# A change to a kernel

A Trainium2 kernel in raw Bass. Each change is traced through the code before it is run; then its result is given, and at the end why.

## The inputs

From the reference program:

~~~python
kernel_name = 'mk_vit_tower_cls_d4_tok_img768_r4_821ad7'
~~~

The reference program's inputs, by name, type and shape:

~~~text
x: float32 [32, 3, 112, 112]
cls_tok: float32 [1, 1, 192]
L0_tok_ln_weight: float32 [3840]
L0_tok_ln_bias: float32 [3840]
L0_tok_proj_weight: float32 [192, 3840]
L0_tok_proj_bias: float32 [192]
L0_attn_A_log: float32 [192, 16]
L0_attn_D_param: float32 [192]
L0_attn_W_bc: float32 [192, 32]
L0_attn_W_dt: float32 [192, 48]
L0_attn_W_dtp: float32 [48, 192]
L0_attn_b_dt: float32 [192]
L0_attn_rms_scale: float32 [192]
L0_ffn_enc_w: float32 [192, 64]
L0_ffn_enc_b: float32 [64]
L0_ffn_sw_w: float32 [64, 8]
L0_ffn_sw_b: float32 [8]
L0_ffn_w1: float32 [8, 192, 64]
L0_ffn_b1: float32 [8, 64]
L0_ffn_w2: float32 [8, 64, 192]
L0_ffn_b2: float32 [8, 192]
L1_attn_Wq: float32 [192, 192]
L1_attn_bq: float32 [192]
L1_attn_Wk: float32 [192, 192]
L1_attn_bk: float32 [192]
L1_attn_Wv: float32 [192, 192]
L1_attn_bv: float32 [192]
L1_ffn_ln1_g: float32 [192]
L1_ffn_ln1_b: float32 [192]
L1_ffn_qkv_w: float32 [576, 192]
L1_ffn_proj_w: float32 [192, 192]
L1_ffn_proj_b: float32 [192]
L1_ffn_ln2_g: float32 [192]
L1_ffn_ln2_b: float32 [192]
L1_ffn_gate_w: float32 [8, 192]
L1_ffn_gate_b: float32 [8]
L1_ffn_w1: float32 [8, 768, 192]
L1_ffn_b1: float32 [8, 768]
L1_ffn_w2: float32 [8, 192, 768]
L1_ffn_b2: float32 [8, 192]
L2_attn_Wq: float32 [192, 192]
L2_attn_bq: float32 [192]
L2_attn_Wkv: float32 [192, 384]
L2_attn_bkv: float32 [384]
L2_attn_Wproj: float32 [192, 192]
L2_attn_bproj: float32 [192]
L2_attn_scale: float32 [1, 12, 1, 1]
L2_ffn_w_router: float32 [192, 8]
L2_ffn_wi: float32 [8, 192, 768]
L2_ffn_wo: float32 [8, 768, 192]
L3_attn_g_mamba: float32 [192]
L3_attn_w_in: float32 [192, 768]
L3_attn_conv_w: float32 [384, 4]
L3_attn_conv_b: float32 [384]
L3_attn_w_xproj: float32 [384, 33]
L3_attn_w_dt: float32 [1, 384]
L3_attn_b_dt: float32 [384]
L3_attn_A_log: float32 [384, 16]
L3_attn_D_skip: float32 [384]
L3_attn_w_out: float32 [384, 192]
L3_attn_g_moe: float32 [192]
L3_attn_w_router: float32 [192, 8]
L3_attn_g_exp: float32 [8, 192]
L3_attn_w1: float32 [8, 192, 768]
L3_attn_w3: float32 [8, 192, 768]
L3_attn_w2: float32 [8, 768, 192]
L3_ffn_router_w: float32 [16, 192]
L3_ffn_w1: float32 [16, 768, 192]
L3_ffn_v1: float32 [16, 768, 192]
L3_ffn_w2: float32 [16, 192, 768]
~~~

## The kernel

This version passes the check below. Parts that the changes do not touch are left out, as marked.

~~~python
import math
from contextlib import ExitStack, contextmanager
import numpy as np
import concourse.bass as bass
from concourse import mybir
F32 = mybir.dt.float32
BF16 = mybir.dt.bfloat16
ALU = mybir.AluOpType
ACT = mybir.ActivationFunctionType
AX = mybir.AxisListType
IMAGES, SEQ, DIM = 32, 50, 192
TOKENS = IMAGES * SEQ
# ... lines 13 to 23 left out
HIDDEN = 768
# ... lines 25 to 27 left out
        self.engine, self.sem, self.done, self.offset = engine, sem, 0, None
# ... lines 29 to 38 left out
class Tower:
    def __init__(self, nc, stack, args, where):
# ... lines 41 to 44 left out
        self.xT = sb("xT", [HALF + 1, 2, TOKENS + 2 * TILE])
        self.bank = [stack.enter_context(nc.psum_tensor(f"bank{i}", [128, 512], F32)) for i in range(8)]
# ... lines 47 to 53 left out
        for name, (at, shape) in where.items():
# ... lines 55 to 58 left out
    def sem(self, name, lasting=False):
        self.sems += 1
        stack = self.stack if lasting else self.new
        sem = stack.enter_context(self.nc.semaphore(f"{name}_{self.sems}"))
# ... lines 63 to 83 left out
def embed(t):
    nc = t.nc
    DEPTH = 4
    with ExitStack() as st:
# ... lines 88 to 107 left out
        with t.block() as block:
            @block.sync
            def _(sp):
# ... lines 111 to 115 left out
                for n in range(TILES):
# ... lines 117 to 124 left out
                    if n >= DEPTH and n % 2 and part < CONST_PARTS:
                        at = slice(width * part // CONST_PARTS, width * (part + 1) // CONST_PARTS)
# ... lines 127 to 129 left out
            def _(dve):
                one = Steps(dve, step)
                nc.vector.memset(onesr[:], 1.0).then_inc(ones_done, 1)
                one(nc.vector.memset(t.xT[:, :, TOKENS:], 0.0))
                one(nc.vector.memset(t.xT[HALF:HALF + 1, :, :], 1.0))
# ... lines 135 to 155 left out
                def variance(g):
                    at = slice(DEPTH * g, DEPTH * (g + 1))
# ... lines 158 to 160 left out
                def scale(g):
                    at = slice(DEPTH * g, DEPTH * (g + 1))
# ... lines 163 to 176 left out
            def _(act):
                nc.scalar.preload_act_table(ACT.Sqrt)
                def root(g):
                    at = slice(DEPTH * g, DEPTH * (g + 1))
# ... lines 181 to 217 left out
def normalise(t, src, eps, *, keep=None, centred=True, gain=None, bias=None, feature_major=True):
    nc = t.nc
    DEPTH = 4
    with ExitStack() as st:
# ... lines 222 to 229 left out
        with t.block() as block:
# ... lines 231 to 272 left out
            def _(act):
                act.wait_ge(var_done, 1)
                nc.scalar.activation(sd[:, 1, :], sd[:, 0, :], ACT.Sqrt).then_inc(root_done, 1)
                if feature_major:
                    act.sem_inc(copied, DEPTH)
                    with act.Fori(0, TILES // DEPTH) as i:
                        for u in range(DEPTH):
# ... lines 280 to 282 left out
                            if gain is None:
                                act.sem_inc(t.passed, 1)
                                nc.scalar.activation(t.xT[0:HALF, :, at], from_psum, ACT.Identity).then_inc(copied, 1)
                            else:
                                for k in range(2):
                                    act.sem_inc(t.passed, 1)
                                    last = nc.scalar.activation(
                                        t.xT[0:HALF, k:k + 1, at], from_psum[:, k:k + 1, :], ACT.Identity,
# ... lines 291 to 304 left out
def softplus(t, z):
# ... lines 306 to 309 left out
    with ExitStack() as st:
# ... lines 311 to 313 left out
        with t.block() as block:
            @block.scalar
            def _(act):
                def exponential(c):
                    act.wait_ge(out_done, c + 1)
                    at = slice(SPAN * c, SPAN * (c + 1))
# ... lines 320 to 586 left out
def layer0_mixer(t):
    nc, w = t.nc, t.w
    normalise(t, t.h, 1e-5)
    with ExitStack() as st:
# ... lines 591 to 595 left out
        mult, low_done, up, biased, coef_done = t.sem("mult"), t.sem("low_done"), t.sem("up"), t.sem("biased"), t.sem("coef_done")
        with t.block() as block:
            @block.tensor
            def _(pe):
                pe.sem_inc(low_done, 1)
                pe.sem_inc(biased, 1)
                with pe.Fori(0, CHUNKS) as c:
                    at = bass.ds(CHUNK * c, CHUNK)
                    pe.wait_ge(low_done, 2 * c + 1)
                    for k in range(2):
                        nc.tensor.matmul(t.bank[0][0:2 * STATES, 0:CHUNK], w["L0_W_bc"][:, k, :], t.xT[0:HALF, k, at],
                                         start=(k == 0), stop=(k == 1))
                    for k in range(2):
                        last = nc.tensor.matmul(t.bank[1][0:RANK, 0:CHUNK], w["L0_W_dt"][:, k, :], t.xT[0:HALF, k, at],
# ... lines 610 to 639 left out
        with ExitStack() as inner:
# ... lines 641 to 644 left out
            with t.block() as block:
# ... lines 646 to 669 left out
                def _(dve):
                    for k in range(2):
                        xk = t.xT[0:HALF, k, 0:TOKENS].rearrange("p (b t) -> p b t", t=SEQ)
# ... lines 673 to 692 left out
        scan(t, u, rate, coef, bc, t.xT, w["L0_D"], y, bilinear=True)
        add_back(t, y, t.h)
def route(t, lhs, gate, experts, picks, masks=None, weights=None, total=None, probs=None):
    nc = t.nc
    size = [TILE, TILES, experts]
    with ExitStack() as st:
# ... lines 699 to 703 left out
        first = t.w["first"][0:TILE, 0:experts].unsqueeze(1).to_broadcast(size)
        with t.block() as block:
# ... lines 706 to 717 left out
            def _(dve):
# ... lines 719 to 723 left out
                for j in range(picks):
# ... lines 725 to 729 left out
                    one(nc.vector.tensor_tensor(eq[:], eq[:], first, ALU.mult))
# ... lines 731 to 764 left out
def layer0_ffn(t):
    nc, w = t.nc, t.w
    normalise(t, t.h, 1e-5)
    with ExitStack() as st:
# ... lines 769 to 775 left out
        with t.block() as block:
# ... lines 777 to 780 left out
            def _(pe):
                for c in range(CHUNKS):
                    at = slice(CHUNK * c, CHUNK * (c + 1))
                    nc.tensor.matmul(t.bank[c][0:L0_CODE, 0:CHUNK], w["L0_enc"][:, 0, :], t.xT[:, 0, at], start=True, stop=False)
                    nc.tensor.matmul(t.bank[c][0:L0_CODE, 0:CHUNK], w["L0_enc"][0:HALF, 1, :], t.xT[0:HALF, 1, at],
# ... lines 786 to 803 left out
        with t.block() as block:
            @block.tensor
            def _(pe):
                pe.sem_inc(down, 4)
                with pe.Fori(0, CHUNKS) as c:
                    at = bass.ds(CHUNK * c, CHUNK)
                    pe.wait_ge(act_done, c * G + G)
                    for m in range(G):
                        for k in range(2):
                            last = nc.tensor.matmul(t.bank[m][:, 0:CHUNK], w["L0_w1"][:, k, 128 * m:128 * (m + 1)],
                                                    t.xT[0:HALF, k, at], start=(k == 0), stop=(k == 1))
# ... lines 815 to 853 left out
def layer1_mixer(t):
    nc, w = t.nc, t.w
    normalise(t, t.h, 1e-5)
    with ExitStack() as st:
# ... lines 858 to 869 left out
        with t.block() as block:
            @block.gpsimd
            def _(pool):
                with pool.Fori(0, TILES // 2) as i:
                    for u in range(2):
                        pool.wait_ge(projected, 2 * i + u + 1)
                        pool.sem_inc(t.passed, 1)
                        nc.gpsimd.tensor_copy(x[:, u], t.xT[:, :, bass.ds(TILE * (2 * i + u), TILE)]).then_inc(staged, 1)
# ... lines 878 to 947 left out
def heads_attention(t, wqkv, wproj, dst, unit):
    nc, w = t.nc, t.w
    GROUPS = HEADS // 4
    with ExitStack() as st:
# ... lines 952 to 971 left out
        with t.block() as block:
            @block.gpsimd
            def _(pool):
                nc.gpsimd.memset(wide[:], 0.0).then_inc(zeroed, 1)
                def stage(n, v):
                    nc.gpsimd.tensor_copy(x[:, v], t.xT[:, :, bass.ds(TILE * n, TILE)]).then_inc(staged, 1)
# ... lines 978 to 993 left out
            def _(pe):
# ... lines 995 to 997 left out
                def project(v):
                    for bank, lo, hi in ((bankQ, 0, 2 * DIM), (bankV, 2 * DIM, 3 * DIM)):
                        nc.tensor.matmul(bank[0:TILE, 0:hi - lo], x[:, v, 0, :], wqkv[:, 0, lo:hi], start=True, stop=False)
                        last = nc.tensor.matmul(bank[0:TILE, 0:hi - lo], x[0:HALF, v, 1, :], wqkv[0:HALF, 1, lo:hi],
# ... lines 1002 to 1009 left out
                def score(v):
                    for g in range(GROUPS):
                        for j in range(4):
                            rows = slice(32 * j, 32 * j + HEAD)
# ... lines 1014 to 1027 left out
                with pe.Fori(0, TILES // 2) as i:
                    for u in range(2):
# ... lines 1030 to 1048 left out
                        for g in range(GROUPS):
                            pe.wait_ge(pT_done, 3 * n + 3 + g + 1)
                            for j in range(4):
                                head = slice(HEAD * (4 * g + j), HEAD * (4 * g + j + 1))
# ... lines 1053 to 1067 left out
            def _(act):
# ... lines 1069 to 1080 left out
                def take_qkT(n, v):
                    act.wait_ge(turned, n + 1)
                    for half in range(2):
                        last = nc.scalar.activation(qkT[:, v, GROUPS * half:GROUPS * (half + 1), :],
                                                    bankT[half][:, 0:GROUPS * TILE].rearrange("p (g n) -> p g n", g=GROUPS),
# ... lines 1086 to 1162 left out
                        nc.vector.reciprocal(red[:, u, 2, :], red[:, u, 1, :]).then_inc(step, 1)
                        highest(n + 1, 1 - u)
                        lengths(n + 2, u)
                        take_qk(n + 2, u)
                        dve.wait_ge(step, 2 * n + 2)
                        dve.wait_ge(weighed, n + 2)
                        nc.vector.tensor_tensor(a[:, u, :].rearrange("p (h e) -> p h e", e=HEAD),
                                                bankO[0:TILE, 0:DIM].rearrange("p (h e) -> p h e", e=HEAD),
                                                red[:, u, 2, :].unsqueeze(2).to_broadcast([TILE, HEADS, HEAD]),
                                                ALU.mult).then_inc(a_done, 1)
                        dve.wait_ge(projected, n + 4)
                        take_v(u)
                        dve.wait_ge(out_done, n + 1)
                        tile = dst[:, bass.ds(n, 1), :]
                        nc.vector.tensor_tensor(tile, tile, bankO[0:TILE, 0:DIM].unsqueeze(1), ALU.add).then_inc(added, 1)
BLOCK = 256
SUBS = BLOCK // 128
REST = DIM - 128
LINE = DIM + REST
def block_count(experts, picks):
    return (TOKENS * picks + experts * (BLOCK - 1)) // BLOCK
MOST_BLOCKS = block_count(16, 4)
MOST_OF_ONE = -(-TOKENS // BLOCK)
SPARE = SUBS * 128
ROUND = float(3 << 22)
def zero_spare(t):
    nc = t.nc
    with ExitStack() as st:
        zeros = t.sbuf("zeros", [128, SUBS, DIM], st)
        zeros_done, zeroed = t.sem("zeros_done"), t.sem("zeroed")
        with t.block() as block:
            @block.gpsimd
            def _(pool):
                nc.gpsimd.memset(zeros[:], 0.0).then_inc(zeros_done, 1)
            @block.sync
            def _(sp):
                sp.wait_ge(zeros_done, 1)
                sp.dma_start(t.sums[TOKENS:TOKENS + SPARE].rearrange("(s p) d -> p s d", p=128), zeros[:]).then_inc(zeroed, 16)
                sp.wait_ge(zeroed, 16)
def experts(t, name, src, dst, masks, share, count, func, gated, norm=None, own_gain=False, out=None):
    nc, w = t.nc, t.w
    K, E, B, M = len(masks), count, block_count(count, len(masks)), HIDDEN // 128
    NQ, PAIRS, KT = SUBS * B, M // 2, 4 * len(masks)
    packed = t.args[f"{name}_packed"]
    WIDTH = packed.shape[2]
    REST_AT = HIDDEN * (2 if gated else 1)
    DOWN_AT = REST_AT + (HIDDEN if gated else HIDDEN // 2)
    EXTRA_AT = DOWN_AT + M * DIM
    ROW = LINE + E
    table = t.tables[E]
    U32 = mybir.dt.uint32
    with ExitStack() as st:
        taken = t.sbuf("taken_by", [TILE, TILES, E], st)
        counts, upto, keep = (t.sbuf(n, [128, E, TILES], st) for n in ("counts", "upto", "keep"))
        more = t.sbuf("more", [128, E, MOST_OF_ONE], st)
        blocks, end, ones = (t.sbuf(n, [128, E], st) for n in ("blocks", "end", "ones"))
        over = t.sbuf("over", [128, B + 1, E], st)
        owner = t.sbuf("owner", [128, B + 1], st)
        owner_row = t.sbuf("owner_row", [128, B + 1], st, U32)
        own = t.sbuf("own", [128, B + 1, E], st)
        part = t.sbuf("part", [TILE, TILES, E], st)
        slot, column, lane = (t.sbuf(n, [TILE, TILES, K], st) for n in ("slot_of", "column_of", "lane_of"))
        in_lane = t.sbuf("in_lane", [TILE, TILES * K, 128], st, BF16)
        in_column = t.sbuf("in_column", [TILE, TILES * K, NQ], st, BF16)
        numbers = t.sbuf("numbers", [TILE, TILES * K, 2, NQ], st, BF16)
        ids, token, pad = t.sbuf("ids", [128, 2, NQ], st), t.sbuf("token", [128, NQ], st), t.sbuf("pad", [128, NQ], st)
        take, put = (t.sbuf(n, [128, NQ], st, U32) for n in ("take", "put"))
        wt = t.sbuf("wt", [128, 2, WIDTH], st)
        x = t.sbuf("xblock", [128, 2, SUBS, ROW], st)
        xT = t.sbuf("xTblock", [128, 2, 2, BLOCK], st)
        hid = t.sbuf("hid", [128, M, BLOCK], st)
        sa = t.sbuf("sa", [128, 2, 2 * BLOCK], st)
        y = t.sbuf("yblock", [128, 2, SUBS, DIM], st)
        shares, gate = t.sbuf("shares", [128, 2, SUBS, E], st), t.sbuf("gate", [128, 2, SUBS], st)
        tables_in, back_in = t.sem("tables_in"), t.sem("back_in")
        taken_done, ranked, step = t.sem("taken_done"), t.sem("ranked"), t.sem("step")
        owner_done, column_done, lane_done = t.sem("owner_done"), t.sem("column_done"), t.sem("lane_done")
        numbers_done, inverted, put_done = t.sem("numbers_done"), t.sem("inverted"), t.sem("put_done")
        x_in = [t.sem("x_in_even", lasting=True), t.sem("x_in_odd", lasting=True)]
        added = [t.sem("added_even", lasting=True), t.sem("added_odd", lasting=True)]
# ... lines 1243 to 1249 stand in the diff
            @block.sync
            def _(sp):
                rows = lambda ap: ap.rearrange("(t p) d -> p t d", p=TILE)
                sp.dma_start(rows(table[:, 0:DIM]), src[:]).then_inc(tables_in, 16)
                sp.dma_start(rows(table[:, DIM:LINE]), src[:, :, 128:DIM]).then_inc(tables_in, 16)
                sp.dma_start(rows(table[:, LINE:ROW]), share[:]).then_inc(tables_in, 16)
                sp.dma_start(rows(t.sums[0:TOKENS]), dst[:]).then_inc(tables_in, 16)
                def load(b, v):
                    expert = sp.value_load(owner_row[0:1, b], min_val=0, max_val=E - 1)
                    sp.dma_start(wt[:, v], packed[bass.ds(expert, 1)].rearrange("a p m -> p (a m)")).then_inc(loaded[v], 16)
                sp.wait_ge(owner_done, 1)
                for v in range(2):
                    load(slice(v, v + 1), v)
                with sp.Fori(0, B // 2 - 1) as i:
                    for v in range(2):
                        sp.wait_ge(down, (2 * i + v) * M + 2 * M)
                        load(bass.ds(2 * i + v + 2, 1), v)
                if own_gain:
                    sp.wait_ge(down, (B - 2) * M + 2 * M)
                    sp.dma_start(wt[:, 0, EXTRA_AT:WIDTH], packed[0, :, EXTRA_AT:WIDTH]).then_inc(loaded[0], 16)
                for v in range(2):
                    sp.wait_ge(added[v], 16 * SUBS * (B // 2))
                if out is None:
                    sp.dma_start(dst[:], rows(t.sums[0:TOKENS])).then_inc(back_in, 16)
                else:
                    whole = lambda ap: ap.rearrange("t d -> (t d)").rearrange("(p n) -> p n", p=128)
                    sp.dma_start(whole(out), whole(t.sums[0:TOKENS])).then_inc(back_in, 16)
                sp.wait_ge(back_in, 16)
            @block.gpsimd
            def _(pool):
                def gather(b):
                    for s in range(SUBS):
                        q = SUBS * (b % B) + s
                        nc.gpsimd.indirect_dma_start(x[:, b % 2, s, :], None, table, bass.IndirectOffsetOnAxis(take[:, q:q + 1], 0)
                                                     ).then_inc(x_in[b % 2], 16)
                def scatter(b):
                    for s in range(SUBS):
                        q = SUBS * b + s
                        nc.gpsimd.indirect_dma_start(t.sums, bass.IndirectOffsetOnAxis(put[:, q:q + 1], 0), y[:, b % 2, s, :], None,
                                                     compute_op=ALU.add).then_inc(added[b % 2], 16)
                pool.wait_ge(tables_in, 64)
                pool.wait_ge(put_done, 1)
                gather(0)
                gather(1)
                for b in range(B):
                    if b + 2 <= B:
                        pool.wait_ge(turned, b + 1)
                        pool.wait_ge(gate_done, b + 1)
                        gather(b + 2)
                    pool.wait_ge(y_done, b + 2)
                    if b:
                        pool.wait_ge(added[(b - 1) % 2], 16 * SUBS * ((b - 1) // 2 + 1))
                        pool.sem_inc(y_free, 1)
                    scatter(b)
                pool.wait_ge(x_in[B % 2], 16 * SUBS * (B // 2 + 1))
            @block.tensor
            def _(pe):
                pe.wait_ge(taken_done, 1)
                nc.tensor.matmul(rank, w["before"], flat(taken[:]), start=True, stop=True)
                nc.tensor.matmul(total, w["all"], flat(taken[:]), start=True, stop=True).then_inc(ranked, 1)
                for n in range(TILES * K):
                    if n % KT == 0:
                        pe.wait_ge(lane_done, n // KT + 1)
                        pe.wait_ge(numbers_done, n // KT + 1)
                    last = nc.tensor.matmul(found, in_lane[:, n, :], numbers[:, n].rearrange("p a q -> p (a q)"),
                                            start=(n == 0), stop=(n == TILES * K - 1))
                last.then_inc(inverted, 1)
                def turn_(v):
                    for s in range(SUBS):
                        for k in range(2):
                            last = nc.tensor.transpose(bankX[:, BLOCK * k + 128 * s:BLOCK * k + 128 * (s + 1)],
                                                       x[:, v, s, 128 * k:128 * (k + 1)], w["ident"])
                    last.then_inc(turned, 1)
                pe.wait_ge(x_in[0], 16 * SUBS)
                turn_(0)
                with pe.Fori(0, B // 2) as i:
                    for v in range(2):
                        b = 2 * i + v
# ... lines 1328 to 1350 stand in the diff
                            if p == 0:
                                pe.wait_ge(y_done, b + 1)
                            for m in (2 * p, 2 * p + 1):
                                for s in range(SUBS):
                                    last = nc.tensor.matmul(bankY[s][:, 0:DIM], hid[:, m, 128 * s:128 * (s + 1)],
                                                            wt[:, v, DOWN_AT + DIM * m:DOWN_AT + DIM * (m + 1)],
                                                            start=(m == 0), stop=(m == M - 1))
                                last.then_inc(down, 1)
                        up(0)
                        up(1)
                        down_(0)
                        up(2)
                        down_(1)
                        pe.wait_ge(x_in[1 - v], 16 * SUBS * (i + 1 + v))
                        turn_(1 - v)
                        down_(2)
            @block.scalar
            def _(act):
                for g in range(TILES // 4):
                    at = slice(KT * g, KT * (g + 1))
                    act.wait_ge(column_done, g + 1)
                    nc.scalar.activation(numbers[:, at, 0, :], in_column[:, at, :], ACT.Identity, scale=w["number"][0:TILE, :])
                    for i in range(4 * g, 4 * g + 4):
                        at = slice(K * i, K * (i + 1))
                        last = nc.scalar.activation(numbers[:, at, 1, :], in_column[:, at, :], ACT.Identity, scale=float(i))
                    last.then_inc(numbers_done, 1)
                def take_xT(v, b):
                    act.wait_ge(turned, b + 1)
                    if own_gain:
                        scale, shift = [wt[:, v, EXTRA_AT + k:EXTRA_AT + k + 1] for k in range(2)], [0.0, 0.0]
                    elif norm is not None:
                        scale, shift = [norm[:, k:k + 1] for k in range(2)], [norm[:, 2 + k:3 + k] for k in range(2)]
                    else:
                        nc.scalar.activation(xT[:, v].rearrange("p k n -> p (k n)"), bankX[:], ACT.Identity).then_inc(xT_done, 1)
                        return
                    for k in range(2):
                        last = nc.scalar.activation(xT[:, v, k, :], bankX[:, BLOCK * k:BLOCK * (k + 1)], ACT.Identity,
                                                    scale=scale[k], bias=shift[k])
                    last.then_inc(xT_done, 1)
                if not gated:
                    act.sem_inc(hid_done, 2)
                if own_gain:
                    act.wait_ge(loaded[0], 16)
                take_xT(0, 0)
                with act.Fori(0, B // 2) as i:
# ... lines 1396 to 1410 stand in the diff
                            act.wait_ge(loaded[1 - v], 16 * i + (16 if v == 0 else 32))
                        take_xT(1 - v, b + 1)
            @block.vector
            def _(dve):
                one = Steps(dve, step)
                for j in range(1, K):
                    one(nc.vector.tensor_tensor(taken[:], taken[:] if j > 1 else masks[0][:], masks[j][:], ALU.add))
                nc.vector.memset(ones[:], 1.0).then_inc(taken_done, 1)
                one(nc.vector.memset(keep[:], 1.0))
                one(nc.vector.memset(keep[:, :, 0:1], 0.0))
                dve.wait_ge(ranked, 1)
                one(nc.vector.tensor_copy(counts[:], total.rearrange("p (i e) -> p e i", e=E)))
                one(nc.vector.tensor_tensor_scan(flat(upto[:]), flat(keep[:]), flat(counts[:]), 0.0, ALU.mult, ALU.add))
                one(nc.vector.tensor_tensor(more[:], upto[:, :, TILES - 1:TILES].to_broadcast([128, E, MOST_OF_ONE]),
                                            w["full"].unsqueeze(1).to_broadcast([128, E, MOST_OF_ONE]), ALU.is_gt))
                one(nc.vector.tensor_reduce(blocks[:], more[:], AX.X, ALU.add))
                one(nc.vector.tensor_tensor_scan(end[:], ones[:], blocks[:], 0.0, ALU.mult, ALU.add))
                one(nc.vector.tensor_tensor(over[:], w["count"][:, 0:B + 1].unsqueeze(2).to_broadcast([128, B + 1, E]),
                                            end[:].unsqueeze(1).to_broadcast([128, B + 1, E]), ALU.is_ge))
                one(nc.vector.tensor_reduce(owner[:], over[:], AX.X, ALU.add))
                one(nc.vector.tensor_scalar(owner[:], owner[:], float(E - 1), None, ALU.min))
                nc.vector.tensor_copy(owner_row[:], owner[:]).then_inc(owner_done, 1)
                one(nc.vector.tensor_tensor(own[:], w["count"][:, 0:E].unsqueeze(1).to_broadcast([128, B + 1, E]),
                                            owner[:].unsqueeze(2).to_broadcast([128, B + 1, E]), ALU.is_equal))
                one(nc.vector.tensor_tensor(blocks[:], end[:], blocks[:], ALU.subtract))
                one(nc.vector.tensor_tensor(upto[:], upto[:], counts[:], ALU.subtract))
                one(nc.vector.scalar_tensor_tensor(upto[:], blocks[:].unsqueeze(2).to_broadcast([128, E, TILES]), float(BLOCK),
                                                   upto[:], ALU.mult, ALU.add))
                one(nc.vector.tensor_tensor(taken[:], upto[0:TILE].rearrange("p e i -> p i e"),
                                            rank.rearrange("p (i e) -> p i e", e=E), ALU.add))
                for j in range(K):
                    one(nc.vector.tensor_tensor(part[:], taken[:], masks[j][:], ALU.mult))
                    one(nc.vector.tensor_reduce(slot[:, :, j], part[:], AX.X, ALU.add))
                one(nc.vector.tensor_scalar(column[:], slot[:], 1.0 / 128, 1.0 / 512 - 0.5, ALU.mult, ALU.add))
                one(nc.vector.tensor_scalar(column[:], column[:], ROUND, None, ALU.add))
                one(nc.vector.tensor_scalar(column[:], column[:], -ROUND, None, ALU.add))
                one(nc.vector.scalar_tensor_tensor(flat(lane[:]), flat(column[:]), -128.0, flat(slot[:]), ALU.mult, ALU.add))
                for g in range(TILES // 4):
                    at = slice(KT * g, KT * (g + 1))
                    for dst_, of, n, done in ((in_column, column, NQ, column_done), (in_lane, lane, 128, lane_done)):
                        nc.vector.tensor_tensor(dst_[:, at, :], w["count"][0:TILE, 0:n].unsqueeze(1).to_broadcast([TILE, KT, n]),
                                                flat(of[:])[:, at].unsqueeze(2).to_broadcast([TILE, KT, n]), ALU.is_equal).then_inc(done, 1)
                dve.wait_ge(inverted, 1)
                one(nc.vector.tensor_copy(flat(ids[:]), found))
                one(nc.vector.scalar_tensor_tensor(token[:], ids[:, 1, :], float(TILE), ids[:, 0, :], ALU.mult, ALU.add))
                one(nc.vector.tensor_scalar(pad[:], token[:], 0.0, None, ALU.is_equal))
                one(nc.vector.tensor_tensor(pad[:], pad[:], w["spare"][:, 0:NQ], ALU.mult))
                nc.vector.tensor_scalar(take[:], token[:], -1.0, 0.0, ALU.add, ALU.max)
                nc.vector.scalar_tensor_tensor(put[:], token[:], -1.0, pad[:], ALU.add, ALU.add).then_inc(put_done, 1)
                dve.sem_inc(down, M)
                dve.sem_inc(y_done, 1)
                dve.sem_inc(y_free, 2)
                if gated:
                    dve.sem_inc(hid_done, 2)
                dve.wait_ge(x_in[0], 16 * SUBS)
                nc.vector.tensor_tensor(shares[:, 0], x[:, 0, :, LINE:ROW], own[:, 0:1, :].to_broadcast([128, SUBS, E]),
                                        ALU.mult).then_inc(shared, 1)
                dve.wait_ge(shared, 1)
                nc.vector.tensor_reduce(gate[:, 0, :], shares[:, 0], AX.X, ALU.add).then_inc(gate_done, 1)
                with dve.Fori(0, B // 2) as i:
                    for v in range(2):
# ... lines 1472 to 1482 stand in the diff
                                                own[:, bass.ds(b + 1, 1), :].to_broadcast([128, SUBS, E]), ALU.mult).then_inc(shared, 1)
                        dve.wait_ge(shared, b + 2)
                        nc.vector.tensor_reduce(gate[:, 1 - v, :], shares[:, 1 - v], AX.X, ALU.add).then_inc(gate_done, 1)
                        dve.wait_ge(down, b * M + 2 * M)
                        dve.wait_ge(y_free, b + 1)
                        dve.wait_ge(gate_done, b + 1)
                        for s in range(SUBS):
                            last = nc.vector.tensor_scalar(y[:, v, s, :], bankY[s][:, 0:DIM], gate[:, v, s:s + 1], None, ALU.mult)
                        last.then_inc(y_done, 1)
def gates(t, w, rows):
    return [w[0:rows, 0, :], w[0:HALF, 1, :]]
def xT_tile(t, rows):
    return lambda i, k: t.xT[0:rows if k == 0 else HALF, k, TILE * i:TILE * (i + 1)]
def add_into(t, dst, src):
    nc = t.nc
    done = t.sem("added_into")
    with t.block() as block:
        @block.vector
        def _(dve):
            nc.vector.tensor_tensor(flat(dst[:]), flat(dst[:]), flat(src[:]), ALU.add).then_inc(done, 1)
def layer1_ffn(t):
    w = t.w
    normalise(t, t.h, 1e-5, keep=t.x, feature_major=False)
    normalise(t, t.x, 1e-5, gain=w["L1_ln1_g"], bias=w["L1_ln1_b"])
    heads_attention(t, w["L1_qkv"], w["L1_proj"], t.x, unit=False)
    add_into(t, t.h, t.x)
    normalise(t, t.x, 1e-5, keep=t.x, gain=w["L1_ln2_g"], bias=w["L1_ln2_b"])
    with ExitStack() as st:
        share = t.sbuf("share8", [TILE, TILES, 8], st)
        shareT = t.sbuf("shareT", [8, 1, TOKENS], st)
        picked = [t.sbuf(f"pick{j}", [TILE, TILES, 8], st) for j in range(2)]
        route(t, xT_tile(t, HALF + 1), gates(t, w["L1_gate"], HALF + 1), 8, 2, masks=picked, weights=share)
        turn(t, share, shareT[:, 0, :])
        add_back(t, shareT, t.h, lambda g, i: w["L1_b2"][:, g, :])
        experts(t, "L1", t.x, t.h, picked, share, 8, ACT.Gelu, gated=False, norm=w["L1_ln2"])
def layer2_mixer(t):
    normalise(t, t.h, 1e-5)
    heads_attention(t, t.w["L2_qkv"], t.w["L2_proj"], t.h, unit=True)
GROUPS2, SLOTS2, CAPACITY = 8, 64, 62
PAIRS2 = GROUPS2 // 2
L2_EXPERTS = 8
def layer2_ffn(t):
    nc, w = t.nc, t.w
    E, M = L2_EXPERTS, HIDDEN // 128
    size = [TILE, TILES, E]
    normalise(t, t.h, 1e-5, keep=t.x)
    with ExitStack() as st:
        combine = t.sbuf("combine", [128, E // 2, TOKENS], st)
        taken = t.sbuf("taken", [HALF, 2, E, GROUPS2, SLOTS2], st)
        with ExitStack() as inner:
            m = [t.sbuf(f"choice{j}", size, inner) for j in range(2)]
            prob, chosen, slot, part = (t.sbuf(n, size, inner) for n in ("prob", "chosen", "slot", "part"))
            total = t.sbuf("total", [TILE, TILES], inner)
            route(t, xT_tile(t, HALF), gates(t, w["L2_gate"], HALF), E, 2, masks=m, total=total, probs=prob)
            ranked, step, slots_done = t.sem("ranked"), t.sem("step"), t.sem("slots_done")
            with t.block() as block:
                view = lambda x, par: x[:].rearrange("p (g a) e -> p g a e", a=2)[:, :, par, :]
                rank = lambda b: t.bank[b][0:TILE, 0:GROUPS2 * E]
                @block.tensor
                def _(pe):
                    for j in range(2):
                        for par in range(2):
                            ahead = [(0, 0), (0, 1), (1, 0), (1, 1)][0:2 * j + par]
                            terms = [(w["before"], view(m[j], par))] + [(w["all"], view(m[a], b)) for a, b in ahead]
                            for n, (lhs, rhs) in enumerate(terms):
                                last = nc.tensor.matmul(rank(2 * j + par).rearrange("p (g e) -> p g e", e=E), lhs[:, 0:TILE], rhs,
                                                        start=(n == 0), stop=(n == len(terms) - 1))
                    last.then_inc(ranked, 1)
                @block.vector
                def _(dve):
                    one = Steps(dve, step)
                    one(nc.vector.tensor_tensor(chosen[:], m[0][:], m[1][:], ALU.add))
                    one(nc.vector.tensor_tensor(prob[:], prob[:], chosen[:], ALU.mult))
                    dve.wait_ge(ranked, 1)
                    for j in range(2):
                        for par in range(2):
                            one(nc.vector.tensor_tensor(view((slot, part)[j], par), view(m[j], par),
                                                        rank(2 * j + par).rearrange("p (g e) -> p g e", e=E), ALU.mult))
                    one(nc.vector.tensor_tensor(slot[:], slot[:], part[:], ALU.add))
                    one(nc.vector.tensor_tensor(slot[:], slot[:], chosen[:], ALU.add))
# ... lines 1563 to 1565 left out
            gated = t.sbuf("gated", [TILE, 2, E, SLOTS2], inner)
# ... lines 1567 to 1569 left out
            with t.block() as block:
                @block.vector
                def _(dve):
                    with dve.Fori(0, GROUPS2) as g:
# ... lines 1574 to 1580 left out
                        for u in range(2):
                            at = bass.ds(2 * g + u, 1)
                            dve.wait_ge(hot_done, 2 * g + u + 1)
                            nc.vector.tensor_tensor(
                                gated[:, u], hot[:, u],
# ... lines 1586 to 1593 left out
                def _(pe):
                    pe.sem_inc(filled, 1)
                    pe.sem_inc(turned, 2)
                    with pe.Fori(0, GROUPS2) as g:
# ... lines 1598 to 1605 left out
                        for u in range(2):
                            pe.wait_ge(gated_done, 2 * g + u + 1)
                            pe.wait_ge(combine_done, 2 * g + u + 1)
                            for b in range(E // 2):
                                last = nc.tensor.transpose(t.bank[2 + u][:, TILE * b:TILE * (b + 1)],
                                                           gated[:, u, 2 * b:2 * b + 2, :].rearrange("p e c -> p (e c)"),
# ... lines 1612 to 1631 left out
        wu = t.sbuf("wu2", [HALF, 2, 2, HIDDEN], inner)
        wd = t.sbuf("wd2", [128, 2, M, DIM], inner)
        hid = t.sbuf("hid2", [128, 2, M, GROUPS2 * SLOTS2], inner)
        loaded, used = [t.sem("loaded_even"), t.sem("loaded_odd")], [t.sem("used_even"), t.sem("used_odd")]
        up_done, hid_done, down, given_done = t.sem("up_done"), t.sem("hid_done"), t.sem("down"), t.sem("given_done")
        with t.block() as block:
# ... lines 1638 to 1649 left out
            def _(pe):
                pe.sem_inc(down, 2 * PAIRS2)
                with pe.Fori(0, E // 2) as i:
                    for v in range(2):
                        e = 2 * i + v
                        pe.wait_ge(loaded[v], 32 * i + 32)
                        for m_ in range(M):
                            pe.wait_ge(hid_done, M * e + m_ + 1)
# ... lines 1658 to 1662 left out
                    for v in range(2):
                        e = 2 * i + v
                        pe.wait_ge(hid_done, M * e + M + 2)
                        for p in range(PAIRS2):
                            pe.wait_ge(given_done, GROUPS2 * e + 2 * p + 2)
                            for m_ in range(M):
                                last = nc.tensor.matmul(t.bank[2 + p][:, 0:DIM], hid[:, v, m_, 2 * SLOTS2 * p:2 * SLOTS2 * (p + 1)],
# ... lines 1670 to 1673 left out
            def _(act):
                act.sem_inc(hid_done, 2)
                with act.Fori(0, E // 2) as i:
                    for v in range(2):
                        e = 2 * i + v
                        for m_ in range(M):
# ... lines 1680 to 1682 left out
                            nc.scalar.activation(hid[:, v, m_, :], t.bank[m_ % 2][:, :], ACT.Relu).then_inc(hid_done, 1)
            @block.vector
            def _(dve):
                dve.sem_inc(given_done, 2 * PAIRS2)
                with dve.Fori(0, E // 2) as i:
                    for v in range(2):
                        rows = slice(SLOTS2 * v, SLOTS2 * (v + 1))
# ... lines 1690 to 1700 left out
def layer3_mixer(t):
# ... lines 1702 to 1705 left out
    with ExitStack() as st:
# ... lines 1707 to 1709 left out
        with ExitStack() as inner:
# ... lines 1711 to 1713 left out
            with t.block() as block:
                @block.tensor
                def _(pe):
                    pe.sem_inc(rate_done, G)
                    with pe.Fori(0, CHUNKS) as c:
                        at = bass.ds(CHUNK * c, CHUNK)
                        pe.wait_ge(rate_done, G * c + G)
                        for m in range(2 * G):
                            for k in range(2):
                                last = nc.tensor.matmul(t.bank[m][:, 0:CHUNK], w["L3_in"][:, k, 128 * m:128 * (m + 1)],
                                                        t.xT[0:HALF, k, at], start=(k == 0), stop=(k == 1))
# ... lines 1725 to 1795 left out
    with ExitStack() as st:
# ... lines 1797 to 1818 left out
        experts(t, "L3m", plain, t.h, picked, share, 8, ACT.Silu, gated=True, own_gain=True)
def layer3_ffn(t, out):
    normalise(t, t.h, 1e-5, keep=t.x)
    with ExitStack() as st:
# ... lines 1823 to 1825 left out
        experts(t, "L3f", t.x, t.h, picked, share, 16, ACT.Silu, gated=True, out=out)
# ... lines 1827 to 1854 left out
def expert_weights(ups, down, extra=None):
    if len(ups) == 2:
        rest = np.concatenate([u[128:] for u in ups])
    else:
        rest = ups[0][128:].reshape(REST, HIDDEN // 256, 2, 128).transpose(2, 0, 1, 3).reshape(128, HIDDEN // 2)
# ... lines 1860 to 1866 left out
def layout(inputs):
# ... lines 1868 to 1882 left out
    for s, (dy, dx) in enumerate(READS):
# ... lines 1884 to 1932 left out
    a["c_full"] = np.tile(BLOCK * np.arange(MOST_OF_ONE, dtype=np.float32), (128, 1))
# ... lines 1934 to 1959 left out
    where, at = {}, 0
# ... lines 1961 to 1965 left out
    for name, (at, shape) in where.items():
# ... lines 1967 to 1978 left out
~~~

## The check

Each version is built for the chip and then run in the instruction-level simulator with its race detector on. The run must end, and the outputs must be finite and agree with the reference within bounds. A version can fail by a data race, a semaphore race, a deadlock, NaN or inf, wrong values, a read of memory that it has not written, or a refusal by the build. The simulator fills memory that was never written with NaN and refuses most reads of bytes that still belong to an earlier tile.

## Change 1, to the kernel above

~~~diff
--- before.py
+++ after.py
@@ -1243,7 +1243,8 @@
         loaded = [t.sem("loaded_even"), t.sem("loaded_odd")]
         turned, xT_done, up_done, silu_done, hid_done, down, y_done, y_free, shared, gate_done = (
             t.sem(n) for n in ("turned", "xT_done", "up_done", "silu_done", "hid_done", "down", "y_done", "y_free", "shared", "gate_done"))
-        bankU, bankX, bankY = ((t.bank[0], t.bank[1]), (t.bank[2], t.bank[3])), t.bank[4], t.bank[5:7]
+        bankU, bankX, bankY = (t.bank[0:2], t.bank[2:4]), t.bank[4], t.bank[5:7]
+        side = lambda v, p: slice(BLOCK * ((PAIRS * v + p) % 2), BLOCK * ((PAIRS * v + p) % 2 + 1))
         rank, total = t.bank[4][0:TILE, 0:TILES * E], t.bank[5][:, 0:TILES * E]
         found = t.bank[6][:, 0:2 * NQ]
         with t.block() as block:
@@ -1328,23 +1329,17 @@
                         pe.wait_ge(xT_done, b + 1)
                         pe.wait_ge(loaded[v], 16 * i + 16)
                         def up(p):
-                            first, second = bankU[(PAIRS * v + p) % 2]
                             pe.wait_ge(hid_done, b * PAIRS + p + 1)
-                            lo, hi = slice(0, REST), slice(REST, 128)
-                            if gated:
-                                for j in range(2):
-                                    m, at = 2 * p + j, slice(BLOCK * j, BLOCK * (j + 1))
-                                    cols = lambda base: slice(base + 128 * m, base + 128 * (m + 1))
-                                    nc.tensor.matmul(first[:, at], wt[:, v, cols(0)], xT[:, v, 0, :], start=True, stop=False)
-                                    nc.tensor.matmul(second[:, at], wt[:, v, cols(HIDDEN)], xT[:, v, 0, :], start=True, stop=False)
-                                    nc.tensor.matmul(first[:, at], wt[lo, v, cols(REST_AT)], xT[lo, v, 1, :], start=False, stop=True)
-                                    last = nc.tensor.matmul(second[:, at], wt[hi, v, cols(REST_AT)], xT[hi, v, 1, :], start=False, stop=True)
-                            else:
-                                for bank, m in ((first, 2 * p), (second, 2 * p + 1)):
-                                    nc.tensor.matmul(bank[:, 0:BLOCK], wt[:, v, 128 * m:128 * (m + 1)], xT[:, v, 0, :], start=True, stop=False)
-                                cols = slice(REST_AT + 128 * p, REST_AT + 128 * (p + 1))
-                                for bank, half in ((first, lo), (second, hi)):
-                                    last = nc.tensor.matmul(bank[:, 0:BLOCK], wt[half, v, cols], xT[half, v, 1, :], start=False, stop=True)
+                            at, lo, hi = side(v, p), slice(0, REST), slice(REST, 128)
+                            cols = lambda base, m: slice(base + 128 * m, base + 128 * (m + 1))
+                            for j in range(2):
+                                for n in range(2 if gated else 1):
+                                    nc.tensor.matmul(bankU[n if gated else j][j if gated else 0][:, at],
+                                                     wt[:, v, cols(HIDDEN * n, 2 * p + j)], xT[:, v, 0, :], start=True, stop=False)
+                            for j in range(2 if gated else 1):
+                                for n, half in enumerate((lo, hi)):
+                                    last = nc.tensor.matmul(bankU[n][j][:, at], wt[half, v, cols(REST_AT, 2 * p + j if gated else p)],
+                                                            xT[half, v, 1, :], start=False, stop=True)
                             last.then_inc(up_done, 1)
                         def down_(p):
                             pe.wait_ge(hid_done, b * PAIRS + p + 3)
@@ -1396,15 +1391,17 @@
                     for v in range(2):
                         b = 2 * i + v
                         for p in range(PAIRS):
-                            first, second = bankU[(PAIRS * v + p) % 2]
+                            at = side(v, p)
                             act.wait_ge(up_done, b * PAIRS + p + 1)
                             if gated:
                                 act.wait_ge(hid_done, b * PAIRS + p + 1)
-                                nc.scalar.activation(sa[:, (PAIRS * v + p) % 2, :], first[:], func).then_inc(silu_done, 1)
+                                for j in range(2):
+                                    last = nc.scalar.activation(sa[:, (PAIRS * v + p) % 2, BLOCK * j:BLOCK * (j + 1)], bankU[0][j][:, at], func)
+                                last.then_inc(silu_done, 1)
                             else:
                                 act.wait_ge(down, b * M + 2 * p + 2)
-                                for bank, m in ((first, 2 * p), (second, 2 * p + 1)):
-                                    last = nc.scalar.activation(hid[:, m, :], bank[:, 0:BLOCK], func,
+                                for j, m in enumerate((2 * p, 2 * p + 1)):
+                                    last = nc.scalar.activation(hid[:, m, :], bankU[j][0][:, at], func,
                                                                 bias=wt[:, v, EXTRA_AT + m:EXTRA_AT + m + 1])
                                 last.then_inc(hid_done, 1)
                         if own_gain:
@@ -1472,11 +1469,13 @@
                         b = 2 * i + v
                         if gated:
                             for p in range(PAIRS):
-                                first, second = bankU[(PAIRS * v + p) % 2]
+                                at = side(v, p)
                                 dve.wait_ge(silu_done, b * PAIRS + p + 1)
                                 dve.wait_ge(down, b * M + 2 * p + 2)
-                                nc.vector.tensor_tensor(hid[:, 2 * p:2 * p + 2, :].rearrange("p m n -> p (m n)"),
-                                                        sa[:, (PAIRS * v + p) % 2, :], second[:], ALU.mult).then_inc(hid_done, 1)
+                                for j in range(2):
+                                    last = nc.vector.tensor_tensor(hid[:, 2 * p + j, :], sa[:, (PAIRS * v + p) % 2, BLOCK * j:BLOCK * (j + 1)],
+                                                                   bankU[1][j][:, at], ALU.mult)
+                                last.then_inc(hid_done, 1)
                         dve.wait_ge(x_in[1 - v], 16 * SUBS * (i + 1 + v))
                         dve.sem_inc(t.passed, 1)
                         nc.vector.tensor_tensor(shares[:, 1 - v], x[:, 1 - v, :, LINE:ROW],
~~~

### Trace

1. The diff, hunk by hunk.
- Hunk 1: `bankU` stays two pairs, banks 0,1 and banks 2,3, now built from list slices; the new `side(v, p)` picks columns 0:256 or 256:512 by the parity of `PAIRS * v + p`.
- Hunk 2: `up(p)` on TensorE now writes `bankU[..][..][:, at]` with `at = side(v, p)`; all `start=True` matmuls come first, then the `stop=True` ones. The wait on `hid_done` and the increment of `up_done` are unchanged.
- Hunk 3: ScalarE reads `bankU[0][j][:, at]` (gated, two activations into halves of `sa`) or `bankU[j][0][:, at]` (not gated, into `hid`). `silu_done` and `hid_done` move to or stay on the last activation.
- Hunk 4: VectorE reads `bankU[1][j][:, at]` in two `tensor_tensor` calls into `hid[:, 2 * p + j, :]`, with `hid_done` on the last.

2. Constants. `HIDDEN = 768` gives M = 6 and PAIRS = 3; BLOCK = 256, REST = 64, SUBS = 2. For the first call, `experts(t, "L1", ..., 8, ACT.Gelu, gated=False)` with two masks, B = (1600·2 + 8·255) // 256 = 5240 // 256 = 20. Numbering the up steps q = 3b + p, the parity of `PAIRS * v + p` equals that of q, since b = 2i + v. A bank is `[128, 512]` fp32, so both sides, columns 0:256 and 256:512, lie inside it. `t.bank` is a list, so `t.bank[0:2][j]` is a valid tensor. No buffer grows.

3. Bank map before and after. Before, step q used the pair `bankU[q % 2]`: even steps banks 0 and 1, odd steps banks 2 and 3. After, in the ungated case, the first loop writes `bankU[j][0]`, banks 0 and 2, and the second loop writes `bankU[n][0]`, again banks 0 and 2, for every q; only the column half alternates. In the gated case `bankU[n][j]` covers banks 0, 1, 2, 3 for every q. Consecutive steps therefore now share banks.

4. Are the operands the same as before? Ungated: start matmuls take `cols(0, 2p + j)` into bank 0 (j = 0) and bank 2 (j = 1); rest matmuls take `cols(REST_AT, p)` with `lo` into bank 0 and `hi` into bank 2, matching the old `(first, lo), (second, hi)`. ScalarE reads bank 0 for m = 2p and bank 2 for m = 2p + 1. Gated: n = 0 takes base 0 and `lo`, n = 1 takes base `HIDDEN` and `hi`, both for m = 2p + j; ScalarE reads n = 0, VectorE n = 1. The pairing is right, each output is 256 columns in one bank, and each VectorE call has one PSUM input and one SBUF input, both from partition 0.

5. Does a `start=True` clear the bits of an open group? The Trainium skill, page PSUM — Partial Sum Buffer, states that such a matmul clears the written-bits of the whole bank but leaves the data, and that matmuls complete in program order. Inside one `up(p)` each bank receives one start and then one accumulate at the same columns: ungated banks 0, 2 then 0, 2; gated 0, 2, 1, 3 then 0, 2, 1, 3. The group of step q is closed before the start of step q + 1 clears the bank, and its data stay readable. The `lo` and `hi` row tiles go to different banks, n = 0 and n = 1. Accumulation is sound.

6. Is the same half reused safely? Step q + 2 overwrites the half of step q. `hid_done` is seeded with 2 (`act.sem_inc(hid_done, 2)` ungated, `dve.sem_inc(hid_done, 2)` gated) and reaches q + 3 once step q is consumed. `pe.wait_ge(hid_done, b * PAIRS + p + 1)` for step q + 2 asks for q + 3, exactly that. In the gated case the VectorE increment follows `dve.wait_ge(silu_done, ...)`, so it also covers the ScalarE reads. The bytes are never overwritten early.

7. Can TensorE write a bank while ScalarE reads the other half? The wait of step q asks for `hid_done >= q + 1`, which only means step q − 2 is consumed. First trip, ungated, b = 0:
- `up(0)` waits for 1, met by the seed, writes banks 0 and 2 at 0:256, and `up_done` becomes 1.
- `up(1)` waits for 2, also met by the seed, and starts at once on banks 0 and 2 at 256:512.
- ScalarE passes `act.wait_ge(up_done, 1)` and `act.wait_ge(down, 2)`, the latter met by `dve.sem_inc(down, M)` = 6, and reads `bankU[0][0][:, 0:256]`, then `bankU[1][0][:, 0:256]`.
No wait puts that read before `up(1)`, and ScalarE does not wait for `up_done >= 2`. A write and a read of bank 0, on all four quadrants, are unordered. The same page of the Trainium skill states that two engines on one bank and quadrant collide even at different columns, raising an error and returning wrong data, and that guarding must go by bank, not by address. This is a PSUM bank conflict on the first trip of the first call.

8. Middle and last trips. At b = 0, `down_(0)` waits for `hid_done >= 3`, so step 0 is consumed; `up(2)` waits for 3 as well, not 4, and writes banks 0 and 2 at 0:256 while ScalarE may read step 1 at 256:512. At b = 9, q = 28 waits for 29, step 26 consumed, while step 27 is read from the same banks. At b = 19, q = 59 waits for 60, step 57 consumed, with step 58 open. Only p = 0 is safe, since the preceding `down_(2)`, of block b − 1, waited for 3(b − 1) + 5 = 3b + 2, the previous step consumed. The overlap recurs twice a block.

9. Gated calls, `L3m` and `L3f`. `up(1)` writes all four banks at 256:512 while ScalarE reads banks 0, 1 and VectorE reads banks 2, 3 at 0:256: the same fault, met later. ScalarE and VectorE stay on different banks from each other.

10. Split instructions and counts. The two activations write disjoint halves of `sa`, and the two `tensor_tensor` calls disjoint rows of `hid`; neither reads its neighbour's output. Both queues are strict FIFO, and each semaphore still gains one per step with the increment on the last instruction, so every wait value holds and no deadlock arises. All of `sa` and `hid` is still written before being read.

11. Weighing. Shapes, operands, accumulation groups and semaphore counts close. The fault is the unordered TensorE write and ScalarE read in banks 0 and 2, structurally unordered on every schedule, first at `up(1)` of block 0 in layer 1. The byte ranges are disjoint, so a detector working only by address would let it through with right values; the check lists bank conflicts among its races. The forecast is failure by a PSUM bank conflict.

Verdict before the run: it fails with a data race (chance of passing: 10 in 100).

### Result

The version failed with a data race.

~~~text
PsumBankConflict: PSUM bank conflict (core 0): Activation READ(bank0) and the earlier PE WRITE(bank0) both use PSUM bank 0, partitions 0-31, and nothing orders them: the earlier instruction is PE instruction #2116 and engine Activation is only synchronized with PE instructions through #2115.
Prior Instruction I-6790 :  PE Matmult wait:S[hid_done_211]>=R[PE_tmp_6787] out=[dt.float32@bank0_set+256:[[512, 128], [1, 256]]] in=[dt.float32@xTblock_135_set:[[1024, 128], [1, 256]], dt.float32@wt_133_set+256:[[4620, 128], [1, 128]]] start_tensor_calc=True stop_tensor_calc=False tile_size=(128, 128) tile_position=(0, 0) 
Current Instruction I-6935 : ACT Activation wait:S[down_212]>=R[Activation_tmp_6932] out=[dt.float32@hid_136_set:[[1536, 128], [1, 256]]] in=[dt.float32@bank0_set:[[512, 128], [1, 256]], dt.float32@wt_133_set+2304:[[4620, 128], [1, 1]], 1, 0] func=ActivationFunctionType.Gelu 
~~~

## Trying a fix

Step 7 found this: PE I-6790 is `up(1)` writing `bank0_set+256`, I-6935 is ScalarE's Gelu read of step 0 in bank 0, synchronized only through #2115. The wait in `up` must cover the previous step's readers, for gated calls too, so one higher.

~~~diff
--- before.py
+++ after.py
@@ -1330,5 +1330,5 @@
                         pe.wait_ge(loaded[v], 16 * i + 16)
                         def up(p):
-                            pe.wait_ge(hid_done, b * PAIRS + p + 1)
+                            pe.wait_ge(hid_done, b * PAIRS + p + 2)
                             at, lo, hi = side(v, p), slice(0, REST), slice(REST, 128)
                             cols = lambda base, m: slice(base + 128 * m, base + 128 * (m + 1))
~~~

With q = 3b + p, `hid_done >= q + 2` means step q − 1 is consumed, and in gated calls its `silu_done` wait covers ScalarE too. The seed of 2 admits the first step. The risk is a deadlock, but `down_(0)` and `down_(1)` already wait for the same counts right after `up(1)` and `up(2)`, and consuming the earlier step needs nothing from the new `up`. ScalarE and VectorE keep separate banks. A fault hidden in the gated calls remains possible. Chance of passing: 90 in 100.

The patched version passed the check.

The pass bears out that bank 0 lacked an order, and that raising the count by one brings no deadlock; the patched version was not run on a chip. The patch cures the fault, in gated calls too, and keeps the column halves. It gives up the overlap of `up(1)` and `up(2)` with the readers of the step before; at p = 0, `down_(2)` had already waited for that count.

## Why change 1 failed

The rule comes from the Trainium skill, PSUM — Partial Sum Buffer: two engines must not share a bank and quadrant at once, even at different columns. Where the accesses overlap on a chip, that page gives a collision error and wrong reads (not run). Before the change, `first, second = bankU[(PAIRS * v + p) % 2]` protected these lines: a step shared banks only with the step two back, which the wait covered.

The trace in hindsight. Step 7 decided it. One statement is false: step 11 says that the check lists bank conflicts among its races, but the check as printed names data races and semaphore races and does not mention banks. The result settles the doubt in step 11: the detector works by bank, not by address alone. Step 2 took the layer 1 call as the first without the calling code being printed; the Gelu in the message fits that call. The overlaps at `up(2)` in step 8 and in the gated calls in step 9 follow from the code, but no run reported them; the patched version has neither, since `up` now waits until the step before is consumed.

To carry over. When a change moves PSUM double-buffering from separate banks to column halves of one bank, list the banks and quadrants each step touches and check that the TensorE wait covers the readers of every earlier step that shares one, not only of the step that used the same columns.
